# A change to a kernel

A Trainium2 kernel in Tile for eight cores. Each change is traced through the code before it is run; then its result is given, and at the end why.

## The inputs

From the reference program:

~~~python
kernel_name = 'mk_adj_preln_d1_adj_r2_4c57ce'
_drawn_inputs = setup_float32
def setup_float32(seed: int=0):
    np.random.seed(seed)
    _w = jnp.asarray
    def _rec_inputs():
        import jax
        import jax.numpy as jnp
        _gk = jax.random.key(0)
        x = -0.0005207 + 1.001 * jax.random.normal(jax.random.fold_in(_gk, 1), (4096, 128), jnp.float32)
        _a = jax.random.bernoulli(jax.random.fold_in(_gk, 2), 0.00390625, (4096, 4096))
        _a = jnp.logical_or(_a, jnp.eye(4096, dtype=bool))
        _af = _a.astype(jnp.float32)
        _af = _af * jax.random.uniform(jax.random.fold_in(_gk, 3), (4096, 4096), jnp.float32, 0.05, 1)
        adj = _af
        return (x, adj)
    x, adj = _rec_inputs()
    def _L0_gnn_setup():
        import jax, jax.numpy as jnp
        import numpy as np
        N = 4096
        D = 128
        L = 3
        def _cxin_conv(x, a, eps, W, b):
            ax = a @ x
            h = ax + (1.0 + eps[0]) * ax
            for i in range(L):
                h = jax.nn.relu(h @ W[i].T + b[i])
            return h
        key = jax.random.key(0)
        ks = jax.random.split(key, 8)
        s = 1.0 / np.sqrt(D)
        return {'x1': jax.random.normal(ks[0], (N, D), jnp.float32), 'x2': jax.random.normal(ks[1], (N, D), jnp.float32), 'G1': jax.random.uniform(ks[2], (N, N), jnp.float32), 'G2': jax.random.uniform(ks[3], (N, N), jnp.float32), 'eps1': jnp.zeros((1,), jnp.float32), 'eps2': jnp.zeros((1,), jnp.float32), 'W1': jax.random.normal(ks[4], (L, D, D), jnp.float32) * s, 'b1': jnp.zeros((L, D), jnp.float32), 'W2': jax.random.normal(ks[5], (L, D, D), jnp.float32) * s, 'b2': jnp.zeros((L, D), jnp.float32), 'Wm': jax.random.normal(ks[6], (D, 2 * D), jnp.float32) * (1.0 / np.sqrt(2 * D)), 'bm': jnp.zeros((D,), jnp.float32)}
    _L0_gnn_all = _L0_gnn_setup()
    _L0_gnn_in = {k: v for k, v in _L0_gnn_all.items() if k in ('x2', 'eps1', 'eps2', 'W1', 'b1', 'W2', 'b2', 'Wm', 'bm')}
    del _L0_gnn_all
    return {'x': x, 'adj': adj, 'L0_gnn_x2': _L0_gnn_in['x2'], 'L0_gnn_eps1': _L0_gnn_in['eps1'], 'L0_gnn_eps2': _L0_gnn_in['eps2'], 'L0_gnn_W1': _L0_gnn_in['W1'], 'L0_gnn_b1': _L0_gnn_in['b1'], 'L0_gnn_W2': _L0_gnn_in['W2'], 'L0_gnn_b2': _L0_gnn_in['b2'], 'L0_gnn_Wm': _L0_gnn_in['Wm'], 'L0_gnn_bm': _L0_gnn_in['bm']}
def setup_float32(seed=0):
    import zlib
    import numpy as np
    out = dict(_drawn_inputs(seed))
    spreads = {'L0_gnn_b1': (0.0, 0.301), 'L0_gnn_b2': (0.0, 0.302), 'L0_gnn_bm': (0.0, 0.1)}
    factors = {}
    for name, (base, spread) in spreads.items():
        noise = np.random.default_rng([zlib.crc32(name.encode()), seed]).standard_normal(out[name].shape)
        drawn = base * np.exp(spread * noise) if base else spread * noise
        out[name] = jnp.asarray(drawn.astype(out[name].dtype))
    for name, factor in factors.items():
        out[name] = (out[name] * factor).astype(out[name].dtype)
    return out
def setup_inputs():
    return {k: jnp.asarray(v).astype(jnp.bfloat16) for k, v in setup_float32(0).items()}
~~~

## The kernel

This version passes the check below.

~~~python
import contextlib
from concourse import mybir
import concourse.bass as bass
from concourse.kernels.custom_comms.operand import get_peer_info
from concourse.libnrt import PhysicalAddress, logical_to_physical_core_id
from concourse.masks import make_identity
BF16 = mybir.dt.bfloat16
F32 = mybir.dt.float32
ACTF = mybir.ActivationFunctionType
ALU = mybir.AluOpType
ENG = mybir.EngineType
N, D, P = 4096, 128, 128
R = N // 8
NCH = 2
CJ = N // 2 // NCH
QJ = CJ // 4
S = CJ // P
NB = S // 2
PIECES = [(0, 256), (256, 256)]
PARTS = [(0, 256), (256, 128), (384, 128)]
WARM = 13
def input_shard_spec():
    return {"adj": (("core_a", "core_b"), "hbm"), "L0_gnn_x2": ("hbm", None)}
def core_at(arm, logical):
    return PhysicalAddress.from_phys(
        logical_to_physical_core_id(logical, arm.node_id_4), node_id=arm.node_id_4)
def kernel(tc, ins, outs):
    nc = tc.nc
    x, adj, x2 = ins["x"], ins["adj"], ins["L0_gnn_x2"]
    W = [ins["L0_gnn_W1"], ins["L0_gnn_W2"]]
    Bv = [ins["L0_gnn_b1"], ins["L0_gnn_b2"]]
    EPS = [ins["L0_gnn_eps1"], ins["L0_gnn_eps2"]]
    Wm, bm = ins["L0_gnn_Wm"], ins["L0_gnn_bm"]
    out = outs[0]
    with contextlib.ExitStack() as st:
        pool = st.enter_context(tc.sbuf_pool(name="sbuf", bufs=1))
        psacc = st.enter_context(tc.psum_pool(name="psacc", bufs=1))
        psw = st.enter_context(tc.psum_pool(name="psw", bufs=4))
        every = [pool.tile([P, 8, n // P, D], BF16, name=f"every{i}") for i, (_, n) in enumerate(PARTS)]
        mine = [pool.tile([P, n // P, D], BF16, name=f"mine{i}") for i, (_, n) in enumerate(PARTS)]
        sendb = pool.tile([P, 2, R], BF16, name="sendb")
        recvb = pool.tile([P, 2, R], BF16, name="recvb")
        zero = pool.tile([P, 512], BF16, name="zero")
        ident = pool.tile([P, P], BF16, name="ident")
        epst = pool.tile([P, 1], F32, name="epst")
        bcol = pool.tile([P, 2, 3], BF16, name="bcol")
        bf = pool.tile([P, 2, 3], F32, name="bf")
        epsb = pool.tile([P, 2], BF16, name="epsb")
        sc = pool.tile([P, 2], F32, name="sc")
        bmb = pool.tile([P, D], BF16, name="bmb")
        nc.vector.memset(epst[:], 1e-5)
        nc.vector.memset(zero[:], 0.0)
        make_identity(nc, ident[:])
        for e in every:
            nc.gpsimd.memset(e[:], 0.0)
        coll = st.enter_context(tc.collective(
            replica_groups=[list(range(8))], shared_outs=[e[:] for e in every] + [recvb[:]], sems=1 + len(PARTS)))
        with nc.allow_non_contiguous_dma(reason="small bias columns"):
            for b in range(2):
                nc.gpsimd.dma_start(out=bcol[:, b, :], in_=Bv[b][:, :].rearrange("l d -> d l"))
        for b in range(2):
            nc.gpsimd.dma_start(out=epsb[:, b:b + 1], in_=EPS[b][:].unsqueeze(0).to_broadcast([P, 1]))
        nc.gpsimd.dma_start(out=bmb[:], in_=bm[:].unsqueeze(0).to_broadcast([P, D]))
        nc.gpsimd.tensor_copy(bf[:], bcol[:])
        nc.gpsimd.tensor_scalar(sc[:], epsb[:], 2.0, None, op0=ALU.add)
        xt = [pool.tile([P, S, D], BF16, name=f"x{k}") for k in range(NCH)]
        x2t = [pool.tile([P, S, D], BF16, name=f"xx{k}") for k in range(NCH)]
        ht = [pool.tile([P, S, D], BF16, name=f"h{k}") for k in range(NCH)]
        w_sb = pool.tile([P, 8, D], BF16, name="w_sb")
        wT = pool.tile([P, 8, D], BF16, name="wT")
        xr = pool.tile([P, 4, D], BF16, name="xr")
        res = pool.tile([P, 4, D], F32, name="res")
        scr = pool.tile([P, 1], F32, name="scr")
        acc_t = [psacc.tile([P, R], F32, name=f"acct{b}") for b in range(2)]
        acc_o = [psacc.tile([P, R], F32, name=f"acco{b}") for b in range(2)]
        class Piece:
            def __init__(self, own, k, r0, n):
                self.own, self.k, self.r0, self.n = own, k, r0, n
                tag = f"{'o' if own else 't'}{k}_{r0}"
                self.raw = pool.tile([P, n // 32, QJ], BF16, name=f"a{tag}")
                self.T = pool.tile([P, NB, n, 2], BF16, name=f"aT{tag}")
            def load(self, eng, base):
                rows = adj[bass.ds(base + self.r0, self.n), self.k * CJ:(self.k + 1) * CJ]
                src = rows.rearrange("(t r) j -> r t j", r=32)
                for a in range(4):
                    eng.dma_start(out=self.raw[32 * a:32 * a + 32, :, :], in_=src[:, :, a * QJ:(a + 1) * QJ])
            def transposes(self, c0=0, c1=None):
                c1 = c1 or self.n
                t0, t1 = c0 // 32, c1 // 32
                a32 = self.raw[:].bitcast(F32).rearrange("p t (c b) -> p t c b", b=NB)
                o32 = self.T[:].rearrange("p b n t -> p (b n t)").bitcast(F32).rearrange("p (b t r) -> p b t r", b=NB, r=32)
                for b in range(NB):
                    nc.vector.transpose(o32[:, b, t0:t1], a32[:, t0:t1, :, b])
            def gemm(self, br, c0=0, c1=None, last=False):
                c1 = c1 or self.n
                src = (ht if br == 0 else x2t)[self.k]
                acc = (acc_o if self.own else acc_t)[br]
                for s in range(S):
                    nc.tensor.matmul(acc[:, self.r0 + c0:self.r0 + c1], src[:, s, :], self.T[:, s // 2, c0:c1, s % 2],
                                     start=False, stop=(last and s == S - 1), skip_group_check=True)
        T = [[Piece(False, k, *p) for p in PIECES] for k in range(NCH)]
        O = [[Piece(True, k, *p) for p in PIECES] for k in range(NCH)]
        def load_x(k, base):
            nc.sync.dma_start(out=xt[k][:], in_=x[bass.ds(base + k * CJ, CJ), :].rearrange("(p s) f -> p s f", p=P))
        def load_x2(eng, k):
            eng.dma_start(out=x2t[k][:], in_=x2[k * CJ:(k + 1) * CJ, :].rearrange("(p s) f -> p s f", p=P))
        def load_w():
            for b in range(2):
                nc.sync.dma_start(out=w_sb[:, 3 * b:3 * b + 3, :], in_=W[b][:, :, :].rearrange("l o d -> o l d"))
            nc.sync.dma_start(out=w_sb[:, 6:8, :], in_=Wm[:, :].rearrange("o (t d) -> o t d", t=2))
        def load_res(pid):
            for r0, n in PARTS:
                q = n // P
                nc.sync.dma_start(out=xr[:, r0 // P:r0 // P + q, :],
                                  in_=x[bass.ds(pid * R + r0, n), :].rearrange("(p q) f -> p q f", q=q))
        rstd = [pool.tile([P, S], F32, name=f"rstd{k}") for k in range(NCH)]
        nb = [pool.tile([P, S], F32, name=f"nb{k}") for k in range(NCH)]
        stt = [pool.tile([P, S // 2, 6], F32, name=f"st{k}") for k in range(NCH)]
        def ln_stats(k):
            for s in range(S // 2):
                nc.vector.bn_stats(out=stt[k][:, s, :], in_=xt[k][:, 2 * s:2 * s + 2, :].rearrange("p s f -> p f s"))
            v = stt[k][:].rearrange("p s (t c) -> p (s t) c", t=2)
            nc.scalar.activation(rstd[k][:], v[:, :, 2], ACTF.Sqrt, bias=epst[:], scale=1.0 / D)
        def ln_finish(k):
            v = stt[k][:].rearrange("p s (t c) -> p (s t) c", t=2)
            nc.vector.reciprocal(rstd[k][:], rstd[k][:])
            nc.vector.scalar_tensor_tensor(out=nb[k][:], in0=v[:, :, 1], scalar=-1.0, in1=rstd[k][:], op0=ALU.mult, op1=ALU.mult)
        def ln_apply(k, s0, s1):
            for s in range(s0, s1):
                nc.scalar.activation(ht[k][:, s, :], xt[k][:, s, :], ACTF.Relu, bias=nb[k][:, s:s + 1], scale=rstd[k][:, s:s + 1])
        def ln_apply_dve(k, s0, s1):
            for s in range(s0, s1):
                nc.vector.tensor_scalar(ht[k][:, s, :], xt[k][:, s, :], rstd[k][:, s:s + 1], nb[k][:, s:s + 1],
                                        op0=ALU.mult, op1=ALU.add)
            nc.vector.tensor_scalar(ht[k][:, s0:s1, :], ht[k][:, s0:s1, :], 0.0, None, op0=ALU.max)
        def w_transposes():
            for br in range(2):
                pt = psw.tile([P, D], BF16, name="pt", tag="w")
                nc.tensor.transpose(pt[:], w_sb[:, 3 * br, :], ident[:])
                nc.scalar.activation(wT[:, 3 * br, :], pt[:], ACTF.Copy, scale=sc[:, br:br + 1])
            for ms in ((1, 2), (4, 5, 6, 7)):
                pt = psw.tile([P, len(ms), D], BF16, name="ptt", tag="w")
                for i, m in enumerate(ms):
                    nc.tensor.transpose(pt[:, i, :], w_sb[:, m, :], ident[:])
                nc.scalar.copy(out=wT[:, ms[0]:ms[-1] + 1, :], in_=pt[:])
        def send_evac():
            nc.scalar.copy(out=sendb[:, 0, :], in_=acc_t[0][:])
            nc.vector.tensor_copy(sendb[:, 1, :], acc_t[1][:])
        def add_theirs(part):
            r0, n = PARTS[part]
            for br in range(2):
                nc.tensor.matmul(acc_o[br][:, r0:r0 + n], ident[:], recvb[:, br, r0:r0 + n], start=False,
                                 stop=True, skip_group_check=True)
        def mlp_steps(part):
            r0, n = PARTS[part]
            q = n // P
            cur = [None, None]
            def evac():
                for br in range(2):
                    t = pool.tile([P, n], BF16, name=f"ax{br}{part}")
                    if br == 0:
                        nc.scalar.copy(out=t[:], in_=acc_o[br][:, r0:r0 + n])
                    else:
                        nc.vector.tensor_copy(t[:], acc_o[br][:, r0:r0 + n])
                    cur[br] = t
            def layer(l):
                for br in range(2):
                    pm = psw.tile([P, n], F32, name="pm", tag="w")
                    nc.tensor.matmul(pm[:], wT[:, 3 * br + l, :], cur[br][:], start=True, stop=True)
                    t = pool.tile([P, n], BF16, name=f"h{br}{part}{l}")
                    if br == 0:
                        nc.scalar.activation(t[:], pm[:], ACTF.Relu, bias=bf[:, br, l:l + 1])
                    else:
                        nc.vector.tensor_scalar(t[:], pm[:], bf[:, br, l:l + 1], 0.0, op0=ALU.add, op1=ALU.max)
                    cur[br] = t
            def merge():
                po = psw.tile([P, q, D], F32, name="po", tag="w")
                for j in range(q):
                    for br in range(2):
                        nc.tensor.matmul(po[:, j, :], cur[br][:].rearrange("f (p q) -> f p q", q=q)[:, :, j],
                                         wT[:, 6 + br, :], start=(br == 0), stop=(br == 1))
                nc.vector.tensor_tensor(out=mine[part][:], in0=po[:],
                                        in1=res[:, r0 // P:r0 // P + q, :], op=ALU.add)
            return [evac] + [lambda l=l: layer(l) for l in range(3)] + [merge]
        def exchange():
            for arm in tc.SwitchCoreId([ENG.Pool]):
                rank = arm.logical % 8
                peer = core_at(arm, arm.logical - rank + (rank ^ 1))
                to, back = get_peer_info(arm.pa, peer), get_peer_info(peer, arm.pa)
                coll.remote_dma(recvb[:], sendb[:], remote_sem=coll.sems[0],
                                pid=to.peer_pid, routing_id=to.peer_routing_id, dma_engine_mask=to.peer_dma_mask)
                coll.wait_inc(coll.sems[0], back.peer_dma_mask.bit_count(), acquire=[recvb[:]])
        def gather(part):
            r0, n = PARTS[part]
            q0, q = r0 // P, n // P
            recv = coll.sems[1 + part]
            for arm in tc.SwitchCoreId([ENG.Pool]):
                rank = arm.logical % 8
                root = arm.logical - rank
                peers = [core_at(arm, root + r) for r in range(8)]
                if rank:
                    to = get_peer_info(arm.pa, peers[0])
                    coll.remote_dma(every[part][:, rank], mine[part][:], remote_sem=recv,
                                    pid=to.peer_pid, routing_id=to.peer_routing_id, dma_engine_mask=to.peer_dma_mask)
                else:
                    inc = sum(get_peer_info(peers[r], peers[0]).peer_dma_mask.bit_count() for r in range(1, 8))
                    coll.wait_inc(recv, inc, acquire=[every[part][:, 1:]])
        def store(part):
            r0, n = PARTS[part]
            q0, q = r0 // P, n // P
            o = out[:, :].rearrange("(c r) f -> c r f", c=8)[:, r0:r0 + n, :].rearrange("c (p q) f -> p c (q f)", q=q)
            nc.sync.dma_start(out=o[:, 1:, :], in_=every[part][:, 1:].rearrange("p c q f -> p c (q f)"))
        def store_own(part):
            r0, n = PARTS[part]
            q0, q = r0 // P, n // P
            nc.sync.dma_start(out=out[r0:r0 + n, :].rearrange("(p q) f -> p (q f)", q=q),
                              in_=mine[part][:].rearrange("p q f -> p (q f)"))
        engines = {ENG.PE, ENG.Activation, ENG.DVE, ENG.SP}
        with tc.manual_schedule(engines=engines):
            load_x2(nc.scalar, 0)
            pid = nc.sync.partition_id()
            half = pid % 2
            base_x = half * (N // 2)
            base_o = half * R
            base_t = R - half * R
            load_x(0, base_x)
            T[0][0].load(nc.sync, base_t)
            T[0][1].load(nc.sync, base_t)
            O[0][0].load(nc.sync, base_o)
            O[0][1].load(nc.sync, base_o)
            load_x(1, base_x)
            load_x2(nc.sync, 1)
            T[1][0].load(nc.sync, base_t)
            T[1][1].load(nc.sync, base_t)
            O[1][0].load(nc.sync, base_o)
            load_w()
            O[1][1].load(nc.sync, base_o)
            load_res(pid)
            nc.scalar.activation(scr[:], epst[:], ACTF.Sqrt)
            for i in range(WARM):
                acc = (acc_t + acc_o)[i % 4]
                nc.tensor.matmul(acc[:], zero[:, 0:P], zero[:], start=True, stop=False, skip_group_check=True)
            ln_stats(0)
            ln_finish(0)
            ln_apply(0, 0, 5)
            T[0][0].transposes()
            ln_apply_dve(0, 5, 8)
            T[0][0].gemm(1)
            T[0][0].gemm(0)
            T[0][1].transposes()
            T[0][1].gemm(1)
            T[0][1].gemm(0)
            for o in O[0]:
                o.transposes()
                o.gemm(1)
                o.gemm(0)
            ln_stats(1)
            ln_finish(1)
            ln_apply(1, 0, 8)
            T[1][0].transposes()
            T[1][0].gemm(1)
            T[1][1].transposes()
            T[1][1].gemm(1)
            T[1][0].gemm(0)
            T[1][1].gemm(0, last=True)
            O[1][0].transposes()
            send_evac()
            w_transposes()
        nc.gpsimd.tensor_tensor(out=res[:], in0=xr[:], in1=bmb[:].unsqueeze(1).to_broadcast([P, 4, D]), op=ALU.add)
        exchange()
        with tc.manual_schedule(engines=engines):
            m = [mlp_steps(i) for i in range(len(PARTS))]
            a, b = O[1]
            a.gemm(1)
            b.transposes(0, 128)
            b.transposes(128, 256)
            a.gemm(0)
            add_theirs(0)
            m[0][0]()
            b.gemm(1, 0, 128)
            m[0][1]()
            b.gemm(0, 0, 128)
            add_theirs(1)
            m[1][0]()
            m[0][2]()
            b.gemm(1, 128, 256)
            m[0][3]()
            m[1][1]()
            b.gemm(0, 128, 256)
            add_theirs(2)
            m[2][0]()
            m[0][4]()
            m[1][2]()
            m[2][1]()
            m[1][3]()
            m[2][2]()
            m[1][4]()
            m[2][3]()
            m[2][4]()
            for part in range(len(PARTS)):
                store_own(part)
        for part in range(len(PARTS)):
            gather(part)
            store(part)
~~~

## The check

Each version is built for the chip and then run in the instruction-level simulator with its race detector on. The run must end, and the outputs must be finite and agree with the reference within bounds. A version can fail by a data race, a semaphore race, a deadlock, NaN or inf, wrong values, a read of memory that it has not written, or a refusal by the build. The simulator fills memory that was never written with NaN and refuses most reads of bytes that still belong to an earlier tile. Tile gives a tile its slot at its first write; tiles of one tag take their slots in the order in which the code first writes them, while other ready work may be reordered; a deadlock over slots is found when the kernel is built.

## Change 1, to the kernel above

~~~diff
--- before.py
+++ after.py
@@ -18,7 +18,7 @@
 NB = S // 2
 PIECES = [(0, 256), (256, 256)]
 PARTS = [(0, 256), (256, 128), (384, 128)]
-WARM = 13
+WARM = 9
 def input_shard_spec():
     return {"adj": (("core_a", "core_b"), "hbm"), "L0_gnn_x2": ("hbm", None)}
 def core_at(arm, logical):
@@ -35,9 +35,8 @@
     with contextlib.ExitStack() as st:
         pool = st.enter_context(tc.sbuf_pool(name="sbuf", bufs=1))
         psacc = st.enter_context(tc.psum_pool(name="psacc", bufs=1))
-        psw = st.enter_context(tc.psum_pool(name="psw", bufs=4))
-        every = [pool.tile([P, 8, n // P, D], BF16, name=f"every{i}") for i, (_, n) in enumerate(PARTS)]
-        mine = [pool.tile([P, n // P, D], BF16, name=f"mine{i}") for i, (_, n) in enumerate(PARTS)]
+        every = [pool.tile([n // 2, 8, 2, D], BF16, name=f"every{i}") for i, (_, n) in enumerate(PARTS)]
+        mine = [pool.tile([n // 2, 2, D], BF16, name=f"mine{i}") for i, (_, n) in enumerate(PARTS)]
         sendb = pool.tile([P, 2, R], BF16, name="sendb")
         recvb = pool.tile([P, 2, R], BF16, name="recvb")
         zero = pool.tile([P, 512], BF16, name="zero")
@@ -55,24 +54,17 @@
             nc.gpsimd.memset(e[:], 0.0)
         coll = st.enter_context(tc.collective(
             replica_groups=[list(range(8))], shared_outs=[e[:] for e in every] + [recvb[:]], sems=1 + len(PARTS)))
-        with nc.allow_non_contiguous_dma(reason="small bias columns"):
-            for b in range(2):
-                nc.gpsimd.dma_start(out=bcol[:, b, :], in_=Bv[b][:, :].rearrange("l d -> d l"))
-        for b in range(2):
-            nc.gpsimd.dma_start(out=epsb[:, b:b + 1], in_=EPS[b][:].unsqueeze(0).to_broadcast([P, 1]))
-        nc.gpsimd.dma_start(out=bmb[:], in_=bm[:].unsqueeze(0).to_broadcast([P, D]))
-        nc.gpsimd.tensor_copy(bf[:], bcol[:])
-        nc.gpsimd.tensor_scalar(sc[:], epsb[:], 2.0, None, op0=ALU.add)
         xt = [pool.tile([P, S, D], BF16, name=f"x{k}") for k in range(NCH)]
         x2t = [pool.tile([P, S, D], BF16, name=f"xx{k}") for k in range(NCH)]
         ht = [pool.tile([P, S, D], BF16, name=f"h{k}") for k in range(NCH)]
-        w_sb = pool.tile([P, 8, D], BF16, name="w_sb")
+        w_sb = pool.tile([P // 2, 6, 2, D], BF16, name="w_sb")
+        wm_sb = pool.tile([P, 2, D], BF16, name="wm_sb")
         wT = pool.tile([P, 8, D], BF16, name="wT")
-        xr = pool.tile([P, 4, D], BF16, name="xr")
-        res = pool.tile([P, 4, D], F32, name="res")
+        xr = [pool.tile([n // 2, 2, D], BF16, name=f"xr{i}") for i, (_, n) in enumerate(PARTS)]
+        res = [pool.tile([n // 2, 2, D], F32, name=f"res{i}") for i, (_, n) in enumerate(PARTS)]
         scr = pool.tile([P, 1], F32, name="scr")
-        acc_t = [psacc.tile([P, R], F32, name=f"acct{b}") for b in range(2)]
-        acc_o = [psacc.tile([P, R], F32, name=f"acco{b}") for b in range(2)]
+        acc_t = [psacc.tile([P, R], F32, name=f"acct{b}", tag=f"t{b}") for b in range(2)]
+        acc_o = [[psacc.tile([P, n], F32, name=f"acco{b}{i}", tag=f"o{b}{i}") for i, (_, n) in enumerate(PARTS)] for b in range(2)]
         class Piece:
             def __init__(self, own, k, r0, n):
                 self.own, self.k, self.r0, self.n = own, k, r0, n
@@ -84,20 +76,26 @@
                 src = rows.rearrange("(t r) j -> r t j", r=32)
                 for a in range(4):
                     eng.dma_start(out=self.raw[32 * a:32 * a + 32, :, :], in_=src[:, :, a * QJ:(a + 1) * QJ])
-            def transposes(self, c0=0, c1=None):
+            def transposes(self, c0=0, c1=None, bs=range(NB)):
                 c1 = c1 or self.n
                 t0, t1 = c0 // 32, c1 // 32
                 a32 = self.raw[:].bitcast(F32).rearrange("p t (c b) -> p t c b", b=NB)
                 o32 = self.T[:].rearrange("p b n t -> p (b n t)").bitcast(F32).rearrange("p (b t r) -> p b t r", b=NB, r=32)
-                for b in range(NB):
+                for b in bs:
                     nc.vector.transpose(o32[:, b, t0:t1], a32[:, t0:t1, :, b])
-            def gemm(self, br, c0=0, c1=None, last=False):
+            def gemm(self, br, c0=0, c1=None, ss=range(S), last=False):
                 c1 = c1 or self.n
                 src = (ht if br == 0 else x2t)[self.k]
-                acc = (acc_o if self.own else acc_t)[br]
-                for s in range(S):
-                    nc.tensor.matmul(acc[:, self.r0 + c0:self.r0 + c1], src[:, s, :], self.T[:, s // 2, c0:c1, s % 2],
-                                     start=False, stop=(last and s == S - 1), skip_group_check=True)
+                r0, r1 = self.r0 + c0, self.r0 + c1
+                if self.own:
+                    dst = [(acc_o[br][i][:, max(r0, p0) - p0:min(r1, p0 + n) - p0], max(r0, p0) - self.r0, min(r1, p0 + n) - self.r0)
+                           for i, (p0, n) in enumerate(PARTS) if p0 < r1 and r0 < p0 + n]
+                else:
+                    dst = [(acc_t[br][:, r0:r1], c0, c1)]
+                for s in ss:
+                    for acc, d0, d1 in dst:
+                        nc.tensor.matmul(acc, src[:, s, :], self.T[:, s // 2, d0:d1, s % 2],
+                                         start=False, stop=(last and s == S - 1), skip_group_check=True)
         T = [[Piece(False, k, *p) for p in PIECES] for k in range(NCH)]
         O = [[Piece(True, k, *p) for p in PIECES] for k in range(NCH)]
         def load_x(k, base):
@@ -106,13 +104,20 @@
             eng.dma_start(out=x2t[k][:], in_=x2[k * CJ:(k + 1) * CJ, :].rearrange("(p s) f -> p s f", p=P))
         def load_w():
             for b in range(2):
-                nc.sync.dma_start(out=w_sb[:, 3 * b:3 * b + 3, :], in_=W[b][:, :, :].rearrange("l o d -> o l d"))
-            nc.sync.dma_start(out=w_sb[:, 6:8, :], in_=Wm[:, :].rearrange("o (t d) -> o t d", t=2))
+                nc.sync.dma_start(out=w_sb[:, 3 * b:3 * b + 3, :, :], in_=W[b][:, :, :].rearrange("l (o e) d -> o l e d", e=2))
+            nc.sync.dma_start(out=wm_sb[:], in_=Wm[:, :].rearrange("o (t d) -> o t d", t=2))
         def load_res(pid):
-            for r0, n in PARTS:
-                q = n // P
-                nc.sync.dma_start(out=xr[:, r0 // P:r0 // P + q, :],
-                                  in_=x[bass.ds(pid * R + r0, n), :].rearrange("(p q) f -> p q f", q=q))
+            for i, (r0, n) in enumerate(PARTS):
+                nc.sync.dma_start(out=xr[i][:], in_=x[bass.ds(pid * R + r0, n), :].rearrange("(p q) f -> p q f", q=2))
+        def load_small():
+            with nc.allow_non_contiguous_dma(reason="small bias columns"):
+                for b in range(2):
+                    nc.scalar.dma_start(out=bcol[:, b, :], in_=Bv[b][:, :].rearrange("l d -> d l"))
+            for b in range(2):
+                nc.scalar.dma_start(out=epsb[:, b:b + 1], in_=EPS[b][:].unsqueeze(0).to_broadcast([P, 1]))
+            nc.scalar.dma_start(out=bmb[:], in_=bm[:].unsqueeze(0).to_broadcast([P, D]))
+            nc.scalar.activation(sc[:], epsb[:], ACTF.Copy, bias=2.0)
+            nc.scalar.copy(out=bf[:], in_=bcol[:])
         rstd = [pool.tile([P, S], F32, name=f"rstd{k}") for k in range(NCH)]
         nb = [pool.tile([P, S], F32, name=f"nb{k}") for k in range(NCH)]
         stt = [pool.tile([P, S // 2, 6], F32, name=f"st{k}") for k in range(NCH)]
@@ -128,59 +133,56 @@
         def ln_apply(k, s0, s1):
             for s in range(s0, s1):
                 nc.scalar.activation(ht[k][:, s, :], xt[k][:, s, :], ACTF.Relu, bias=nb[k][:, s:s + 1], scale=rstd[k][:, s:s + 1])
-        def ln_apply_dve(k, s0, s1):
-            for s in range(s0, s1):
-                nc.vector.tensor_scalar(ht[k][:, s, :], xt[k][:, s, :], rstd[k][:, s:s + 1], nb[k][:, s:s + 1],
-                                        op0=ALU.mult, op1=ALU.add)
-            nc.vector.tensor_scalar(ht[k][:, s0:s1, :], ht[k][:, s0:s1, :], 0.0, None, op0=ALU.max)
         def w_transposes():
             for br in range(2):
-                pt = psw.tile([P, D], BF16, name="pt", tag="w")
-                nc.tensor.transpose(pt[:], w_sb[:, 3 * br, :], ident[:])
-                nc.scalar.activation(wT[:, 3 * br, :], pt[:], ACTF.Copy, scale=sc[:, br:br + 1])
-            for ms in ((1, 2), (4, 5, 6, 7)):
-                pt = psw.tile([P, len(ms), D], BF16, name="ptt", tag="w")
-                for i, m in enumerate(ms):
-                    nc.tensor.transpose(pt[:, i, :], w_sb[:, m, :], ident[:])
-                nc.scalar.copy(out=wT[:, ms[0]:ms[-1] + 1, :], in_=pt[:])
+                pt = psacc.tile([P, 512], F32, name="pt", tag=f"t{br}")[:].bitcast(BF16)
+                for l in range(3):
+                    for e in range(2):
+                        c = l * D + e * (D // 2)
+                        nc.tensor.transpose(pt[:, c:c + D // 2], w_sb[:, 3 * br + l, e, :], ident[0:P // 2, 0:P // 2])
+                nc.tensor.transpose(pt[:, 3 * D:4 * D], wm_sb[:, br, :], ident[:])
+                pv = pt[:, 0:3 * D].rearrange("p (l e o) -> p l e o", l=3, e=2)
+                wv = wT[:, 3 * br:3 * br + 3, :].rearrange("p l (o e) -> p l e o", e=2)
+                nc.scalar.activation(wv[:, 0], pv[:, 0], ACTF.Copy, scale=sc[:, br:br + 1])
+                nc.scalar.copy(out=wv[:, 1:3], in_=pv[:, 1:3])
+                nc.scalar.copy(out=wT[:, 6 + br, :], in_=pt[:, 3 * D:4 * D])
         def send_evac():
             nc.scalar.copy(out=sendb[:, 0, :], in_=acc_t[0][:])
             nc.vector.tensor_copy(sendb[:, 1, :], acc_t[1][:])
         def add_theirs(part):
             r0, n = PARTS[part]
             for br in range(2):
-                nc.tensor.matmul(acc_o[br][:, r0:r0 + n], ident[:], recvb[:, br, r0:r0 + n], start=False,
+                nc.tensor.matmul(acc_o[br][part][:], ident[:], recvb[:, br, r0:r0 + n], start=False,
                                  stop=True, skip_group_check=True)
         def mlp_steps(part):
             r0, n = PARTS[part]
-            q = n // P
             cur = [None, None]
             def evac():
                 for br in range(2):
                     t = pool.tile([P, n], BF16, name=f"ax{br}{part}")
                     if br == 0:
-                        nc.scalar.copy(out=t[:], in_=acc_o[br][:, r0:r0 + n])
+                        nc.scalar.copy(out=t[:], in_=acc_o[br][part][:])
                     else:
-                        nc.vector.tensor_copy(t[:], acc_o[br][:, r0:r0 + n])
+                        nc.vector.tensor_copy(t[:], acc_o[br][part][:])
                     cur[br] = t
             def layer(l):
                 for br in range(2):
-                    pm = psw.tile([P, n], F32, name="pm", tag="w")
-                    nc.tensor.matmul(pm[:], wT[:, 3 * br + l, :], cur[br][:], start=True, stop=True)
+                    pm = psacc.tile([P, 512], F32, name="pm", tag=f"o{br}{part}")
+                    nc.tensor.matmul(pm[:, 0:n], wT[:, 3 * br + l, :], cur[br][:], start=True, stop=True)
                     t = pool.tile([P, n], BF16, name=f"h{br}{part}{l}")
                     if br == 0:
-                        nc.scalar.activation(t[:], pm[:], ACTF.Relu, bias=bf[:, br, l:l + 1])
+                        nc.scalar.activation(t[:], pm[:, 0:n], ACTF.Relu, bias=bf[:, br, l:l + 1])
                     else:
-                        nc.vector.tensor_scalar(t[:], pm[:], bf[:, br, l:l + 1], 0.0, op0=ALU.add, op1=ALU.max)
+                        nc.vector.tensor_scalar(t[:], pm[:, 0:n], bf[:, br, l:l + 1], 0.0, op0=ALU.add, op1=ALU.max)
                     cur[br] = t
             def merge():
-                po = psw.tile([P, q, D], F32, name="po", tag="w")
-                for j in range(q):
+                po = psacc.tile([P, 512], F32, name="po", tag=f"o0{part}")
+                for j in range(2):
                     for br in range(2):
-                        nc.tensor.matmul(po[:, j, :], cur[br][:].rearrange("f (p q) -> f p q", q=q)[:, :, j],
+                        nc.tensor.matmul(po[0:n // 2, j * D:(j + 1) * D], cur[br][:].rearrange("f (p q) -> f p q", q=2)[:, :, j],
                                          wT[:, 6 + br, :], start=(br == 0), stop=(br == 1))
-                nc.vector.tensor_tensor(out=mine[part][:], in0=po[:],
-                                        in1=res[:, r0 // P:r0 // P + q, :], op=ALU.add)
+                nc.vector.tensor_tensor(out=mine[part][:], in0=po[0:n // 2, 0:2 * D].rearrange("p (q f) -> p q f", q=2),
+                                        in1=res[part][:], op=ALU.add)
             return [evac] + [lambda l=l: layer(l) for l in range(3)] + [merge]
         def exchange():
             for arm in tc.SwitchCoreId([ENG.Pool]):
@@ -207,13 +209,11 @@
                     coll.wait_inc(recv, inc, acquire=[every[part][:, 1:]])
         def store(part):
             r0, n = PARTS[part]
-            q0, q = r0 // P, n // P
-            o = out[:, :].rearrange("(c r) f -> c r f", c=8)[:, r0:r0 + n, :].rearrange("c (p q) f -> p c (q f)", q=q)
+            o = out[:, :].rearrange("(c r) f -> c r f", c=8)[:, r0:r0 + n, :].rearrange("c (p q) f -> p c (q f)", q=2)
             nc.sync.dma_start(out=o[:, 1:, :], in_=every[part][:, 1:].rearrange("p c q f -> p c (q f)"))
         def store_own(part):
             r0, n = PARTS[part]
-            q0, q = r0 // P, n // P
-            nc.sync.dma_start(out=out[r0:r0 + n, :].rearrange("(p q) f -> p (q f)", q=q),
+            nc.sync.dma_start(out=out[r0:r0 + n, :].rearrange("(p q) f -> p (q f)", q=2),
                               in_=mine[part][:].rearrange("p q f -> p (q f)"))
         engines = {ENG.PE, ENG.Activation, ENG.DVE, ENG.SP}
         with tc.manual_schedule(engines=engines):
@@ -237,19 +237,23 @@
             O[1][1].load(nc.sync, base_o)
             load_res(pid)
             nc.scalar.activation(scr[:], epst[:], ACTF.Sqrt)
+            accs = acc_t + acc_o[0] + acc_o[1]
+            for acc in accs:
+                nc.tensor.matmul(acc[:], zero[:, 0:P], zero[:, 0:acc.shape[1]], start=True, stop=False, skip_group_check=True)
             for i in range(WARM):
-                acc = (acc_t + acc_o)[i % 4]
-                nc.tensor.matmul(acc[:], zero[:, 0:P], zero[:], start=True, stop=False, skip_group_check=True)
+                nc.tensor.matmul(acc_t[i % 2][:], zero[:, 0:P], zero[:], start=False, stop=False, skip_group_check=True)
+            t0, t1 = T[0]
             ln_stats(0)
+            t0.transposes(bs=[0])
             ln_finish(0)
-            ln_apply(0, 0, 5)
-            T[0][0].transposes()
-            ln_apply_dve(0, 5, 8)
-            T[0][0].gemm(1)
-            T[0][0].gemm(0)
-            T[0][1].transposes()
-            T[0][1].gemm(1)
-            T[0][1].gemm(0)
+            ln_apply(0, 0, 8)
+            t0.transposes(bs=[1, 2, 3])
+            t0.gemm(1)
+            t1.transposes()
+            t0.gemm(0, ss=range(0, 3))
+            t1.gemm(1)
+            t0.gemm(0, ss=range(3, 8))
+            t1.gemm(0)
             for o in O[0]:
                 o.transposes()
                 o.gemm(1)
@@ -257,6 +261,7 @@
             ln_stats(1)
             ln_finish(1)
             ln_apply(1, 0, 8)
+            load_small()
             T[1][0].transposes()
             T[1][0].gemm(1)
             T[1][1].transposes()
@@ -265,8 +270,8 @@
             T[1][1].gemm(0, last=True)
             O[1][0].transposes()
             send_evac()
-            w_transposes()
-        nc.gpsimd.tensor_tensor(out=res[:], in0=xr[:], in1=bmb[:].unsqueeze(1).to_broadcast([P, 4, D]), op=ALU.add)
+        for i, (r0, n) in enumerate(PARTS):
+            nc.gpsimd.tensor_tensor(out=res[i][:], in0=xr[i][:], in1=bmb[0:n // 2, :].unsqueeze(1).to_broadcast([n // 2, 2, D]), op=ALU.add)
         exchange()
         with tc.manual_schedule(engines=engines):
             m = [mlp_steps(i) for i in range(len(PARTS))]
@@ -274,6 +279,7 @@
             a.gemm(1)
             b.transposes(0, 128)
             b.transposes(128, 256)
+            w_transposes()
             a.gemm(0)
             add_theirs(0)
             m[0][0]()
@@ -284,8 +290,8 @@
             m[1][0]()
             m[0][2]()
             b.gemm(1, 128, 256)
+            m[1][1]()
             m[0][3]()
-            m[1][1]()
             b.gemm(0, 128, 256)
             add_theirs(2)
             m[2][0]()
~~~

### Trace

1. The diff, hunk by hunk:
   - `WARM` goes from 13 to 9.
   - The `psw` pool goes. `every` and `mine` get `n // 2` partitions and two rows per partition.
   - The gpsimd loads of `bcol`, `epsb` and `bmb`, with `bf` and `sc`, move to `load_small` on ACT.
   - `w_sb` becomes [64,6,2,128], and `wm_sb` is new. `xr` and `res` become one tile per part.
   - `acc_t` takes tags t0, t1. `acc_o` becomes six tiles with tags o00 to o12.
   - `transposes` gains `bs`. `gemm` gains `ss` and splits own pieces over parts.
   - `ln_apply_dve` goes.
   - `w_transposes` writes tags t0, t1. `pm` and `po` reuse the o tags.
   - `store` and `store_own` use q=2.
   - The opening matmuls, the first-chunk order, the place of `w_transposes` and the order of m[1][1] and m[0][3] change.

2. PSUM space. Tags t0, t1, o00, o01, o02, o10, o11, o12 with `bufs=1` make eight slots. The widest tile is [P,512] F32, which is 2048 bytes, one bank. Eight banks exist and no other PSUM pool remains. It fits exactly.

3. Do all accumulators open properly? `for acc in accs` runs eight `start=True` matmuls: 512 columns for t0 and t1, then 256, 128, 128 for each branch. The Trainium skill states that a first matmul clears the bits of its bank and sets those of the columns it writes. Each accumulator has its own bank, so no opening disturbs another. Nine warm matmuls then add zero to `acc_t` with `start=False`. Every column a gemm later adds to holds a zero with its bit set.

4. Split in `gemm`. O[0][0] gives r0=0, r1=256: only part 0, `acc[:, 0:256]`, operand columns 0:256. O[0][1] gives r0=256, r1=512. Part 0 fails `r0 < p0 + n` (256 < 256). Part 1 gives columns 0:128 from 0:128; part 2 gives 0:128 from 128:256. In the tail, `b.gemm(1, 128, 256)` gives r0=384, r1=512: part 1 fails 384 < 384, and part 2 takes operand 128:256. All 512 rows are covered once. `t0.gemm(0, ss=range(0, 3))` and `range(3, 8)` together cover s=0..7.

5. First chunk order. NB = 8 // 2 = 4, so `bs=[0]` and `bs=[1, 2, 3]` write all four blocks of `t0.T` before `t0.gemm(1)`. `ln_apply(0, 0, 8)` writes all eight slices of `ht[0]`, replacing the removed DVE slices 5 to 7. The DVE transpose ahead of `ln_finish(0)` waits only for a load on SP, and ACT waits only for statistics already issued. No cycle arises.

6. `load_small`. Writers: `bcol`, `epsb` and `bmb` by ACT DMAs, with no cast (bf16 to bf16), so HWDGE is permitted. The column load is 3 elements per partition, far below the descriptor limit. `sc` is Copy with an immediate bias of 2.0, following `func(scale * in + bias)`, so 2 + eps, equal to the old add. The skill mentions separate operand handling for Copy without spelling it out; an immediate bias is nonetheless among the operands it lists. `bf` is a converting copy. First reads are `w_transposes`, the layers and the gpsimd addition, all later in the code, so Tile puts a dependency on each.

7. Weight layout. `"l (o e) d -> o l e d"` puts W[l, 2o+e, d] at `w_sb[o, l, e, d]`, 64 partitions. The transpose takes [64,128] with a 64 by 64 identity and writes [128,64] at c = l*128 + e*64. For l=0: c=0, 64; for l=2: 256, 320. `wm_sb` fills 384:512. All starts are 4-byte aligned with even counts, so paired two-byte writes land properly. `pt` is F32 bitcast to BF16, matching the input dtype. `pv` is (l, e, o), and `wv` sends it to `(o e)`, restoring 2o+e. Layer 0 alone is scaled. `wm_sb[:, br, :]` is transposed into `wT[:, 6 + br, :]`. The old values come back.

8. Can `pt` reach bank t0 or t1 while its earlier tile is live? The last accesses to `acc_t` are in `send_evac`, ACT for 0 and DVE for 1. `pt` is first written later by PE, so the slot waits for those reads. Those reads need gemms issued earlier on PE, never later ones. The group for branch 1 has no `stop=True`, which raises a group-check question: its matmuls carry `skip_group_check=True`, and `last_mm` has no hardware effect. How the checker remembers skipped groups is not shown, so a small residue stays.

9. Reuse of o tags. Part 0: `add_theirs(0)` finishes o00 and o10, evac reads both, then `pm` of layer 0 takes them. Layer 1 takes them after ACT (branch 0) and DVE (branch 1) evacuate. Layer 2 repeats this, and `po` takes o00 after layer 2's ACT read. In part 1, m[1][0] follows `add_theirs(1)`, and m[1][1] comes after it. In part 2, `b.gemm(0, 128, 256)` and `add_theirs(2)` precede m[2][0]. Each waited read stands earlier on ACT or DVE and depends on earlier PE work, so swapping m[1][1] and m[0][3] closes no cycle. Only 0:n of `pm` is written, and only 0:n is read.

10. Merge for n=128: the stationary operand is [128,64] with step 2, and the output is `po[0:64, 0:128]`, then `128:256`. Group j=0 is complete before j=1's start clears the bits, so its data survives. The addition reads [64,2,128] from PSUM and the matching `res[part]`; only one input is in PSUM. Row 2p+q agrees with `xr`, `store_own` and `store`, all at q=2.

11. Gather. `every[part][:, rank]` is [64,2,128] for the short parts, equal to `mine`. The wait counts come from the mask's bit count, which shape does not enter, and 64 partitions divide over 16 engines. The leftover `q0, q` in `gather` is unused. All of `every` is still memset before the collective opens.

12. `res` on gpsimd stays outside PSUM and reads `bmb[0:n // 2]`, all SBUF from partition 0. It comes ahead of `exchange`, waiting only on ACT and SP loads already issued. SBUF grows by roughly 8 KiB on a base near 100 KiB, far from the limit.

13. Weighing: no step yields a fault. The riskiest new access is the write of `pt` into the banks of `acc_t`; it is closed by `send_evac` standing earlier as the last reader under the same tags. The residue is the handling of unstopped groups and of Copy with a bias. The forecast is that the version passes.

Verdict before the run: it passes the check (chance of passing: 83 in 100).

### Result

The version passed the check.

## Why change 1 passed

A near version was refused by the build:

~~~text
ValueError: Not enough space for pool "psw" with 8 kb per partition, max_allocated=0 in MemoryType.PSUM. There was 0 banks left
Pool allocated at kernel.py:48
~~~

From that version to this one (the hunks that bear on the fault; 2 others are left out):

~~~diff
--- before.py
+++ after.py
@@ -36,5 +36,4 @@
         pool = st.enter_context(tc.sbuf_pool(name="sbuf", bufs=1))
         psacc = st.enter_context(tc.psum_pool(name="psacc", bufs=1))
-        psw = st.enter_context(tc.psum_pool(name="psw", bufs=4))
         every = [pool.tile([n // 2, 8, 2, D], BF16, name=f"every{i}") for i, (_, n) in enumerate(PARTS)]
         mine = [pool.tile([n // 2, 2, D], BF16, name=f"mine{i}") for i, (_, n) in enumerate(PARTS)]
@@ -65,6 +64,6 @@
         res = [pool.tile([n // 2, 2, D], F32, name=f"res{i}") for i, (_, n) in enumerate(PARTS)]
         scr = pool.tile([P, 1], F32, name="scr")
-        acc_t = [psacc.tile([P, R], F32, name=f"acct{b}") for b in range(2)]
-        acc_o = [[psacc.tile([P, n], F32, name=f"acco{b}{i}") for i, (_, n) in enumerate(PARTS)] for b in range(2)]
+        acc_t = [psacc.tile([P, R], F32, name=f"acct{b}", tag=f"t{b}") for b in range(2)]
+        acc_o = [[psacc.tile([P, n], F32, name=f"acco{b}{i}", tag=f"o{b}{i}") for i, (_, n) in enumerate(PARTS)] for b in range(2)]
         class Piece:
             def __init__(self, own, k, r0, n):
@@ -136,20 +135,16 @@
                 nc.scalar.activation(ht[k][:, s, :], xt[k][:, s, :], ACTF.Relu, bias=nb[k][:, s:s + 1], scale=rstd[k][:, s:s + 1])
         def w_transposes():
-            def w_transpose(dst, m):
-                if m >= 6:
-                    nc.tensor.transpose(dst, wm_sb[:, m - 6, :], ident[:])
-                else:
+            for br in range(2):
+                pt = psacc.tile([P, 512], F32, name="pt", tag=f"t{br}")[:].bitcast(BF16)
+                for l in range(3):
                     for e in range(2):
-                        nc.tensor.transpose(dst.rearrange("p (o e) -> p o e", e=2)[:, :, e], w_sb[:, m, e, :],
-                                            ident[0:P // 2, 0:P // 2])
-            for br in range(2):
-                pt = psw.tile([P, 512], F32, name="pt", tag="w")[:].bitcast(BF16)
-                w_transpose(pt[:, 0:D], 3 * br)
-                nc.scalar.activation(wT[:, 3 * br, :], pt[:, 0:D], ACTF.Copy, scale=sc[:, br:br + 1])
-            for ms in ((1, 2), (4, 5, 6, 7)):
-                pt = psw.tile([P, 512], F32, name="ptt", tag="w")[:].bitcast(BF16)
-                for i, m in enumerate(ms):
-                    w_transpose(pt[:, i * D:(i + 1) * D], m)
-                nc.scalar.copy(out=wT[:, ms[0]:ms[-1] + 1, :].rearrange("p m d -> p (m d)"), in_=pt[:, 0:len(ms) * D])
+                        c = l * D + e * (D // 2)
+                        nc.tensor.transpose(pt[:, c:c + D // 2], w_sb[:, 3 * br + l, e, :], ident[0:P // 2, 0:P // 2])
+                nc.tensor.transpose(pt[:, 3 * D:4 * D], wm_sb[:, br, :], ident[:])
+                pv = pt[:, 0:3 * D].rearrange("p (l e o) -> p l e o", l=3, e=2)
+                wv = wT[:, 3 * br:3 * br + 3, :].rearrange("p l (o e) -> p l e o", e=2)
+                nc.scalar.activation(wv[:, 0], pv[:, 0], ACTF.Copy, scale=sc[:, br:br + 1])
+                nc.scalar.copy(out=wv[:, 1:3], in_=pv[:, 1:3])
+                nc.scalar.copy(out=wT[:, 6 + br, :], in_=pt[:, 3 * D:4 * D])
         def send_evac():
             nc.scalar.copy(out=sendb[:, 0, :], in_=acc_t[0][:])
@@ -173,5 +168,5 @@
             def layer(l):
                 for br in range(2):
-                    pm = psw.tile([P, 512], F32, name="pm", tag="w")
+                    pm = psacc.tile([P, 512], F32, name="pm", tag=f"o{br}{part}")
                     nc.tensor.matmul(pm[:, 0:n], wT[:, 3 * br + l, :], cur[br][:], start=True, stop=True)
                     t = pool.tile([P, n], BF16, name=f"h{br}{part}{l}")
@@ -182,5 +177,5 @@
                     cur[br] = t
             def merge():
-                po = psw.tile([P, 512], F32, name="po", tag="w")
+                po = psacc.tile([P, 512], F32, name="po", tag=f"o0{part}")
                 for j in range(2):
                     for br in range(2):
@@ -246,7 +241,6 @@
             for acc in accs:
                 nc.tensor.matmul(acc[:], zero[:, 0:P], zero[:, 0:acc.shape[1]], start=True, stop=False, skip_group_check=True)
-            wp = psw.tile([P, 512], F32, name="wp", tag="w")
             for i in range(WARM):
-                nc.tensor.matmul(wp[:], zero[:, 0:P], zero[:], start=True, stop=True)
+                nc.tensor.matmul(acc_t[i % 2][:], zero[:, 0:P], zero[:], start=False, stop=False, skip_group_check=True)
             t0, t1 = T[0]
             ln_stats(0)
~~~

The change could most easily have broken on PSUM space. The Trainium skill gives 8 banks of 2 KiB per partition, and Tile pads each PSUM tile here to one bank.

In the near version `psacc` with `bufs=1` already holds eight tiles: two `acc_t` and six `acc_o`, eight banks. Its line `psw = st.enter_context(tc.psum_pool(name="psw", bufs=4))` asks for four more, 4 × 2 KiB = 8 KiB. The message says exactly that: pool "psw", "8 kb per partition", "0 banks left". The refusal comes at build, before anything runs.

In this version that pool is gone. `tag=f"t{b}"` and `tag=f"o{b}{i}"` name eight slots. `pt` takes `t{br}`, `pm` takes `o{br}{part}`, `po` takes `o0{part}`, and the warm matmuls write `acc_t[i % 2]` instead of `wp`. So the count stays at eight.

Sharing is safe because each slot's earlier tile is read out first: `send_evac()` precedes `w_transposes()`, and `evac` and each layer's read of `pm` (ACT for branch 0, DVE for branch 1) precede the next `pm` or `po` in code order. No such reader needs PE work issued after it, so no cycle arises. The original kernel fitted both pools with four accumulators plus four `psw` banks.

The trace in hindsight. Step 2 decided the space question: tags t0, t1 and o00 to o12 are eight one-bank slots. Steps 8 and 9 closed the reuse of those banks. Recounted, the SBUF growth of step 12 is 7680 bytes per partition, matching its "roughly 8 KiB".

Two doubts rested on unprinted behaviour: the groups left without `stop=True` in step 8, and Copy with an immediate bias in step 6. The pass shows that the build and the simulator accept both here. A run on the chip was not made.

To carry over. When PSUM accumulators are split into more tiles of at most 2 KiB per partition, count one bank per tag and buffer over all PSUM pools open together against eight. Where scratch tiles then share an accumulator's tag, check that its last reader comes earlier in code order and needs no later work of the new writer's engine.
